# A change to a kernel

A Trainium2 kernel in raw Bass. Each change is traced through the code before it is run; then its result is given, and at the end why.

## The inputs

From the reference program:

~~~python
kernel_name = 'mk_gps_d1_gnn_r8_930cc9'
~~~

The reference program's inputs, by name, type and shape:

~~~text
x: float32 [1250, 512]
src: int32 [41250]
dst: int32 [41250]
edge_weight: float32 [41250]
L0_gnn_W: float32 [512, 512]
L0_gnn_alpha: float32 []
L0_mix_W_qkv: float32 [512, 1536]
L0_mix_random_matrix: float32 [64, 32]
L0_mix_W_out: float32 [512, 512]
L0_mix_b_out: float32 [512]
L0_ffn_gate_w: float32 [8, 512]
L0_ffn_gate_b: float32 [8]
L0_ffn_w1: float32 [8, 512, 2048]
L0_ffn_b1: float32 [8, 2048]
L0_ffn_w2: float32 [8, 2048, 512]
L0_ffn_b2: float32 [8, 512]
~~~

## The kernel

This version passes the check below. Parts that the changes do not touch are left out, as marked.

~~~python
from contextlib import ExitStack
import concourse.bass as bass
from concourse import mybir
ALU = mybir.AluOpType
ACT = mybir.ActivationFunctionType
AX_X = mybir.AxisListType.X
F32 = mybir.dt.float32
F32R = mybir.dt.float32r
BF16 = mybir.dt.bfloat16
I32 = mybir.dt.int32
U32 = mybir.dt.uint32
P = 128
class Chain:
    def __init__(self, eng, sem):
        self.eng, self.sem, self.n = eng, sem, 0
    def __call__(self, ins):
        ins.then_inc(self.sem, 1)
        self.n += 1
        self.eng.wait_ge(self.sem, self.n)
class Region:
    def __init__(self, nc, start):
        self.nc, self.at = nc, -(-start // 32) * 32
    def __call__(self, name, shape, dt=F32):
        t = self.nc.alloc_sbuf_tensor_at(name, shape, dt, offset=self.at)
        size = mybir.dt.size(dt)
        for n in shape[1:]:
            size *= n
        self.at += -(-size // 32) * 32
        assert self.at <= self.nc.sbuf_usable_end, (name, self.at, self.nc.sbuf_usable_end)
        return t
def ds(start, size):
    return bass.ds(start, size)
def gps_layer(nc, x, src, dst, edge_weight, gnn_W, gnn_alpha, W_qkv, R_feat, W_out, b_out,
              gate_w, gate_b, w1, b1, w2, b2, out):
    N, D = x.shape
    E = src.shape[0]
    HD, FD = R_feat.shape
    NH = D // HD
    NE, _, HID = w1.shape
    TOPK = 2
    CAP = int(1.2 * N / NE)
    EPS = 1e-5
    TP = 125
    T = N // TP
    KD = D // P
    NF = NH * FD
    assert T * TP == N and TOPK == 2
    GC, WIN = 5, 26
    GE = GC * P
    FULL = E // GE
    TAIL = E - FULL * GE
    KEYS = T * WIN
    RING = 2
    PSR = 3
    GPI = 6
    TURNS = -(-E // (GE * GPI))
    G = TURNS * GPI
    assert GPI % RING == 0 and GPI % PSR == 0 and TURNS == T + 1 and 0 < TAIL and FULL < G
    NWIN = -(-N // WIN)
    AW = max(NWIN * WIN, N + WIN)
    SLOTS = 188
    SB = 96
    BLOCKS = (slice(0, SB), slice(SB, SLOTS))
    ROWS = 2 * SB
    TRASH = NE * ROWS
    HT = HID // P
    CH = 4
    NCH = HT // CH
    NP = 2 * NCH
    WR = 4
    LEAD = WR - 1
    assert SLOTS >= CAP and CH == KD and WR == NCH
    xg_rows = nc.dram_tensor("xg_rows", (TRASH + TOPK * N, D), F32, kind="Internal").ap()
    y_rows = nc.dram_tensor("y_rows", (NE * ROWS, D), F32, kind="Internal").ap()
    ctx = ExitStack()
    with ctx:
        def sem(name):
            return ctx.enter_context(nc.semaphore(name))
        bank = [ctx.enter_context(nc.psum_tensor(f"bank{i}", [P, 512], F32)) for i in range(8)]
        keep = Region(nc, nc.sbuf_base)
        X = keep("X", [TP, T + 1, D])
# ... lines 82 to 95 left out
        zero_c = keep("zero_c", [P, 1])
        lg = keep("lg", [TP, T, NE])
        eps_c = keep("eps_c", [TP, 1])
        scat_idx = keep("scat_idx", [TP, TOPK * T], U32)
# ... lines 100 to 102 left out
        A = graph("A", [TP, T, AW])
# ... lines 104 to 117 left out
        KV = graph("KV", [P, 2, 260])
        shared = graph.at
        H_hi = graph("H_hi", [TP, T, D], F32R)
        QT = graph("QT", [P, 2, N])
        Wo_hi = Region(nc, graph.at)("Wo_hi", [P, KD, D], F32R)
        xnT = graph("xnT", [P, KD, TP])
        V = graph("V", [TP, D])
# ... lines 125 to 130 left out
        wcat_at = graph.at
# ... lines 132 to 169 left out
        zero_rows = first("zero_rows", [SB, D])
# ... lines 171 to 181 left out
        moe = Region(nc, keep.at)
        raw = moe("raw", [P, WR, CH, 512])
        parts = moe("parts", [P, WR, 2, CH, 512], F32R)
        over_ = moe.at
        shp = [TP, T, NE]
        flat = [TP, T * NE]
# ... lines 188 to 191 left out
        cmp_gt = moe("cmp_gt", [TP, T * NE, NE])
        cmp_eq = moe("cmp_eq", [TP, T * NE, NE])
        lower_e = moe("lower_e", [TP, NE, NE])
        rank = moe("rank", flat)
        earlier = moe("earlier", flat)
        is_k = moe("is_k", [TP, TOPK, T * NE])
        routed = moe("routed", flat)
        wm = moe("wm", flat)
# ... lines 200 to 210 left out
        room = moe("room", [TP, 2, NE])
        fits = moe("fits", [TP, 2, T * NE])
        sel = moe("sel", flat, BF16)
        first_row = moe("first_row", flat)
        slot = moe("slot", [TP, 2, T * NE])
        p_sel = moe("p_sel", flat)
        trash = moe("trash", [TP, TOPK * T])
# ... lines 218 to 222 left out
        rows2 = Region(nc, wcat_at)
        xn2 = rows2("xn2", [TP, T, D])
        em = Region(nc, over_)
        xg = em("xg", [SB, 2, D])
        xgT = em("xgT", [P, KD, 2 * SLOTS], F32R)
        yT = em("yT", [P, KD, SLOTS])
        y_cross = em("y_cross", [P, KD, SLOTS])
        y = em("y", [SB, 2, D])
        hid = em("hid", [P, HT, 2 * SLOTS], F32R)
        pre = em("pre", [P, 4, SLOTS])
        gel = em("gel", [P, 4, SLOTS])
        got_low = em("got_low", [TP, T, D])
        cm = Region(nc, keep.at)
        got = cm("got", [TP, T, D])
        res = cm("res", [TP, T, D])
        assert cm.at <= over_
# ... lines 239 to 242 left out
        xg_zeroed = sem("xg_zeroed")
# ... lines 244 to 262 left out
        route_consts = sem("route_consts"); route_step = sem("route_step"); exp_ready = sem("exp_ready")
        over_ready = sem("over_ready"); over_out = sem("over_out"); srch_step = sem("srch_step")
        mask_ready = sem("mask_ready"); rank_out = sem("rank_out"); idx_ready = sem("idx_ready")
        gath_ready = sem("gath_ready"); scattered = sem("scattered")
        raw_in = [sem(f"raw_in{i}") for i in range(WR)]
        w_hi_ready = sem("w_hi_ready"); w_lo_ready = sem("w_lo_ready"); w_end_hi = sem("w_end_hi"); w_end_ready = sem("w_end_ready"); piece_out = sem("piece_out")
        xg_in = sem("xg_in"); xgT_out = sem("xgT_out"); x_hi_ready = sem("x_hi_ready"); x_lo_ready = sem("x_lo_ready")
# ... lines 270 to 276 left out
        EDGE_STEPS, EXP_AT, GEN_STEPS, SRCH, ROUNDS, ROUNDS_TURN = 8, 2, 8, 8, 15, 5
        S_QKT, S_EDGE = 0, 2 * KD
        S_MAP = S_EDGE + 7
        S_GT = S_MAP + 4
        S_SMALL = S_GT + KD
        N_SETUP = S_SMALL + 1
        block = ctx.enter_context(nc.Block())
        def bc(ap, shape):
            return ap.to_broadcast(shape)
        def row3(t):
            return t[:, :].rearrange("g (c p) -> g c p", c=GC)
        @block.sync
        def _(sp):
            sp.wait_ge(rows_zeroed, 1)
            for row, vec in ((row_src, src), (row_dst, dst), (row_w, edge_weight)):
                sp.dma_start(row[0:FULL, :], vec[0:FULL * GE].rearrange("(g e) -> g e", e=GE)).then_inc(edges_in, 16)
                sp.dma_start(row[FULL:FULL + 1, 0:TAIL], vec[FULL * GE:E].rearrange("(a e) -> a e", a=1)).then_inc(edges_in, 16)
            sp.dma_start(raw_qk[:], W_qkv[:, 0:2 * D].rearrange("(k p) n -> p k n", p=P)).then_inc(qk_in, 16)
            sp.wait_ge(consts_made, 1)
            for j in range(2):
                sp.dma_start(Rbd[j * HD:(j + 1) * HD, j * FD:(j + 1) * FD], R_feat).then_inc(r_in, 16)
            for p in (slice(0, 112), slice(112, TP)):
                sp.dma_start(X[p, 0:T, :], x.rearrange("(t p) d -> p t d", p=TP)[p]).then_inc(x_in, 16)
            sp.dma_start(raw_g[:], gnn_W.rearrange("(k p) n -> p k n", p=P)).then_inc(g_in, 16)
            sp.dma_start(Wcat[:, :, D:2 * D], W_qkv[:, 2 * D:3 * D].rearrange("(k p) n -> p k n", p=P)).then_inc(v_in, 16)
            sp.dma_start(Wo[:], W_out.rearrange("(k p) n -> p k n", p=P)).then_inc(wo_in, 16)
            sp.dma_start(bo_all[:], b_out.partition_broadcast(TP)).then_inc(bo_in, 16)
            sp.dma_start(xg_rows[0:TRASH, :].rearrange("(b p) d -> p b d", p=SB),
                         bc(zero_rows[:, :].unsqueeze(1), [SB, TRASH // SB, D])).then_inc(xg_zeroed, 16)
            sp.wait_ge(x2_ready, T)
            def load_piece(e, c):
                if c < NCH:
                    part = w1[ds(e, 1), :, c * 512:(c + 1) * 512].rearrange("e (k p) h -> p (e k) h", p=P)
                else:
                    part = w2[ds(e, 1), (c - NCH) * 512:(c - NCH + 1) * 512, :].rearrange("e (j p) d -> p (e j) d", p=P)
                sp.dma_start(raw[:, c % WR], part).then_inc(raw_in[c % WR], 16)
            def load_xg(e):
                sp.dma_start(xg[:], xg_rows[ds(e * ROWS, ROWS), :].rearrange("(c p) d -> p c d", p=SB)).then_inc(xg_in, 16)
            def store_y(e):
                sp.wait_ge(y_ready, 2 * e + 4)
                sp.dma_start(y_rows[ds(e * ROWS, ROWS), :].rearrange("(c p) d -> p c d", p=SB), y[:]).then_inc(y_stored, 16)
            def expert(e, first, last_one):
                if not last_one:
                    sp.wait_ge(xgT_out, e * 2 + 2)
                    load_xg(e + 1)
                for c in range(NP):
                    ahead = c + LEAD + WR
                    if not last_one or ahead < NP:
                        sp.wait_ge(w_lo_ready, e * NP + (c + LEAD + 1))
                        sp.wait_ge(w_end_ready, e * NP + (c + LEAD + 1))
                        load_piece(e + ahead // NP, ahead % NP)
                    if c == 1 and not first:
                        store_y(e - 1)
            for c in range(WR):
                load_piece(0, c)
            sp.wait_ge(scattered, 16 * TOPK * T)
            sp.wait_ge(xg_zeroed, 16)
            sp.wait_ge(gath_ready, 1)
            load_xg(0)
            for c in range(LEAD):
                sp.wait_ge(w_lo_ready, c + 1)
                sp.wait_ge(w_end_ready, c + 1)
                load_piece(0, WR + c)
            expert(0, True, False)
            with sp.Fori(1, NE - 1) as e:
                expert(e, False, False)
            expert(NE - 1, False, True)
            store_y(NE - 1)
            for t in range(T):
                sp.wait_ge(res_ready, t + 1)
                sp.dma_start(out[t * TP:(t + 1) * TP, :], res[:, t, :]).then_inc(stored, 16)
            sp.wait_ge(stored, 16 * T)
        @block.gpsimd
        def _(pool):
# ... lines 351 to 358 left out
            g.memset(Rbd[:], 0.0).then_inc(consts_made, 1)
            pool.wait_ge(consts_made, 1)
            g.affine_select(out=ident[:], in_=ident[:], compare_op=ALU.not_equal, fill=1.0, base=0,
                            pattern=[[-1, P]], channel_multiplier=1).then_inc(ident_made, 1)
            g.affine_select(out=valid[:], in_=valid[:], compare_op=ALU.is_gt, fill=0.0, base=E,
                            pattern=[[-1, GE]], channel_multiplier=-GE).then_inc(consts_made, 1)
            g.iota(iota_r[:], [[1, P]], base=0, channel_multiplier=0, allow_small_or_imprecise_dtypes=True)
            g.iota(iota_k[:], [[1, KEYS]], base=0, channel_multiplier=0, allow_small_or_imprecise_dtypes=True)
# ... lines 367 to 373 left out
            g.memset(tri_b[:], 1.0).then_inc(consts_made, 1)
            pool.wait_ge(consts_made, 3)
            g.affine_select(out=tri_b[:], in_=tri_b[:], compare_op=ALU.is_gt, fill=0.0, base=0,
                            pattern=[[1, TP]], channel_multiplier=-1).then_inc(consts_made, 1)
            g.memset(A[:], 0.0).then_inc(A_step, 1)
            def distances(gi, s):
                g.tensor_tensor(away[:, s], bc(iota_k[:, :].unsqueeze(1), [P, GC, KEYS]),
                                bc(col_key[:, ds(gi, 1), :].rearrange("p a c -> p (a c)").unsqueeze(2), [P, GC, KEYS]),
                                ALU.subtract).then_inc(away_ready, 1)
            pool.wait_ge(act_setup, S_MAP)
            for s in range(RING):
                distances(s, s)
            with pool.Fori(1, G // RING) as n:
                for s in range(RING):
                    pool.wait_ge(key_ready, n * RING + (s + 1 - RING))
                    distances(n * RING + s, s)
            pool.wait_ge(x2_ready, T)
            g.memset(lower_e[:], 1.0).then_inc(route_consts, 1)
            pool.wait_ge(route_consts, 1)
            g.affine_select(out=lower_e[:], in_=lower_e[:], compare_op=ALU.is_gt, fill=0.0, base=0,
                            pattern=[[1, NE], [-1, NE]], channel_multiplier=0).then_inc(route_consts, 1)
            g.iota(first_row[:], [[0, T], [ROWS, NE]], base=0, channel_multiplier=0, allow_small_or_imprecise_dtypes=True)
            g.iota(trash[:], [[N, TOPK], [TP, T]], base=TRASH, channel_multiplier=1,
                   allow_small_or_imprecise_dtypes=True).then_inc(route_consts, 1)
            pool.wait_ge(idx_ready, 1)
            pool.wait_ge(xn2_kept, T)
            pool.wait_ge(xg_zeroed, 16)
            for t in range(T):
                for k in range(TOPK):
                    g.indirect_dma_start(out=xg_rows, out_offset=bass.IndirectOffsetOnAxis(ap=scat_idx[:, k * T + t:k * T + t + 1], axis=0),
                                         in_=xn2[:, t, :], in_offset=None).then_inc(scattered, 16)
            with pool.Fori(0, NE * NP // WR) as n:
                for c in range(WR):
                    pool.wait_ge(w_hi_ready, (n * WR + c) * (CH - 1) + 1)
                    g.tensor_tensor(parts[:, c, 0, CH - 1, :], raw[:, c, CH - 1, :], bc(zero_c[:, 0:1], [P, 512]), ALU.add).then_inc(w_end_hi, 1)
                    pool.wait_ge(w_hi_ready, (n * WR + c) * (CH - 1) + (CH - 1))
                    g.tensor_tensor(parts[:, c, 1, CH - 2, :], raw[:, c, CH - 2, :], parts[:, c, 0, CH - 2, :].bitcast(F32), ALU.subtract)
                    pool.wait_ge(w_end_hi, n * WR + (c + 1))
                    g.tensor_tensor(parts[:, c, 1, CH - 1, :], raw[:, c, CH - 1, :], parts[:, c, 0, CH - 1, :].bitcast(F32),
                                    ALU.subtract).then_inc(w_end_ready, 1)
            pool.wait_ge(gath_ready, 1)
            def gather(to, k, t, rows):
                return g.indirect_dma_start(out=to, out_offset=None, in_=rows,
                                            in_offset=bass.IndirectOffsetOnAxis(ap=gath_idx[:, k * T + t:k * T + t + 1], axis=0))
            pool.wait_ge(y_stored, 16 * NE)
            for t in range(T):
                gather(got_low[:, t, :], 0, t, y_rows[0:(NE - 1) * ROWS, :]).then_inc(got_low_in[2 * t // T], 16)
            pool.wait_ge(y_stored, 16 * (NE + 1))
            for t in range(T):
                gather(got[:, t, :], 1, t, y_rows).then_inc(got_in[t], 16)
        @block.tensor
        def _(pe):
            mm, tr = nc.tensor.matmul, nc.tensor.transpose
            def begin(k):
                if k >= 8:
                    pe.wait_ge(act_setup, k - 7)
                return bank[k % 8]
# ... lines 431 to 473 left out
            PT, PA, PB, PKV, PKS = bank[3], bank[4], bank[5], bank[6], bank[7]
            def products(ps, slot):
                for j in range(GC):
                    for part in range(2):
                        last = mm(ps[:, 0:KEYS], src_w[:, slot, j, part * P:(part + 1) * P], key1h[:, slot, j, :],
                                  start=(j == 0 and part == 0), stop=(j == GC - 1 and part == 1))
                return last
            def group(gi, s):
                pe.wait_ge(src_ready, gi + 1)
                pe.wait_ge(key_ready, gi + 1)
                products(bank[s % PSR], s % RING).then_inc(grp_out, 1)
            def tile_work(i, first):
                G_ = lambda s: group(i * GPI + s, s)
# ... lines 487 to 492 left out
                def project(ps, cols, ks):
                    for k in ks:
                        last = mm(ps, xnT[:, k, :], Wcat[:, k, cols], start=(k == 0), stop=(k == KD - 1))
                    return last
# ... lines 497 to 534 left out
            PZ, PN, PG, PM, PX, PL = bank[4], bank[5], bank[0], bank[1], bank[2], bank[7]
            SPLIT = ((0, 0), (0, 1), (1, 0))
            def gate(t):
                for k in range(KD):
                    last = mm(PL[0:TP, 0:NE], xn2T[:, k, :], gwT[:, k, :], start=(k == 0), stop=(k == KD - 1))
                last.then_inc(gate_out, 1)
            def turn_xn2(t):
                pe.wait_ge(xn2_ready, t + 1)
                for k in range(KD):
                    last = tr(PX[:, k * TP:(k + 1) * TP], xn2_t[:, k * P:(k + 1) * P], ident[0:TP, 0:TP])
                last.then_inc(xn2T_out, 1)
# ... lines 546 to 591 left out
            def ranks(ps, mask):
                mm(ps[0:TP, 0:T * NE], tri_b[:], mask[:], start=True, stop=False, skip_group_check=True)
                for s in range(1, T):
                    last = mm(ps[0:TP, s * NE:T * NE], ones_b[:], mask[:, 0:(T - s) * NE], start=False,
                              stop=(s == T - 1), skip_group_check=True)
                last.then_inc(rank_out, 1)
# ... lines 598 to 602 left out
            PH, PX, PO = (bank[0], bank[1], bank[4]), (bank[2], bank[3]), (*bank[5:8], bank[4])
            WIDE = max(SLOTS, 256)
            def turn_in(e):
                pe.wait_ge(xg_in, (e + 1) * 16)
                for h in range(2):
                    for k in range(2):
                        for c in range(2):
                            n = BLOCKS[c].stop - BLOCKS[c].start
                            o = k * SLOTS + c * SB
                            last = tr(PX[h][:, o:o + n], xg[0:n, c, (2 * h + k) * P:(2 * h + k + 1) * P], ident[0:n, 0:n])
                    last.then_inc(xgT_out, 1)
            def turn_out(e):
                pe.wait_ge(yT_ready, e + 1)
                for c in range(2):
                    for d in range(KD):
                        last = tr(PX[c][0:BLOCKS[c].stop - BLOCKS[c].start, d * P:(d + 1) * P], yT[:, d, BLOCKS[c]], ident[:])
                    last.then_inc(y_out, 1)
            def split_product(ps, slot, row, col, moving, start, stop):
                cols = slice(col * P, (col + 1) * P)
                mm(ps[:, 0:2 * SLOTS], parts[:, slot, 0, row, cols], moving, start=start, stop=False, skip_group_check=True)
                return mm(ps[:, 0:WIDE], parts[:, slot, 1, row, cols], moving[:, 0:WIDE], start=False, stop=stop,
                          skip_group_check=True)
            def expert(e, first, last_one):
                for c in range(NP):
                    pe.wait_ge(w_lo_ready, e * NP + (c + 1))
                    pe.wait_ge(w_end_ready, e * NP + (c + 1))
                    if c == 0:
                        pe.wait_ge(x_hi_ready, e * 2 + 2)
                        pe.wait_ge(x_lo_ready, e * 2 + 2)
                    if c == NP - 1 and not last_one:
                        pe.wait_ge(y_ready, e * 2 + 2)
                        turn_in(e + 1)
                    for j in range(CH):
                        if c < NCH:
                            q = CH * c + j
                            pe.wait_ge(pre_ready, e * HT + (q + 1))
                            if q == 2 and not first:
                                pe.wait_ge(yT_ready, e)
                            for k in range(KD):
                                last = split_product(PH[q % 3], c % WR, k, j, xgT[:, k, :], k == 0, k == KD - 1)
                            last.then_inc(hid_out, 1)
                        else:
                            q = CH * (c - NCH) + j
                            if q % 2 == 0:
                                pe.wait_ge(hid_lo_ready, e * (HT // 2) + (q // 2 + 1))
                            for d in range(KD):
                                if q == 0 and d == KD - 1:
                                    pe.wait_ge(pre_ready, e * HT + (HT + 2))
                                last = split_product(PO[d], c % WR, j, d, hid[:, q, :], q == 0, q == HT - 1)
                    if c >= NCH:
                        last.then_inc(piece_out, 1)
                    if c == 0 and not first:
                        turn_out(e - 1)
# ... lines 656 to 662 left out
        def _(act):
# ... lines 664 to 669 left out
            def take(k):
                act.wait_ge(pe_setup, k + 1)
                return bank[k % 8]
            def square(gi, s):
                act.wait_ge(away_ready, gi + 1)
                av(away[:, s % RING], away[:, s % RING], ACT.Square).then_inc(square_ready, 1)
            def one_hot(gi, s, free=None):
                act.wait_ge(square_ready, gi + 1)
                if free is not None:
                    act.wait_ge(grp_out, free)
                av(key1h[:, s % RING], away[:, s % RING], ACT.Relu, bias=1.0, scale=-1.0).then_inc(key_ready, 1)
# ... lines 681 to 709 left out
            PT, PA, PB, PKV, PKS = bank[3], bank[4], bank[5], bank[6], bank[7]
            def ahead(i, s, last_turn=False):
                gi = i * GPI
                if not last_turn or s + 1 < GPI:
                    one_hot(gi + (s + 1), s + 1, gi + (s + 1))
                if not last_turn or s + 2 < GPI:
                    square(gi + (s + 2), s + 2)
# ... lines 717 to 742 left out
            PG, PX = bank[0], bank[2]
# ... lines 744 to 747 left out
            def at_hi(t, half):
                tiles = slice(half * T // 2, (half + 1) * T // 2)
                av(At[:, 0, tiles, :], A[:, tiles, ds(t * TP, TP)], ACT.Copy).then_inc(at_hi_ready, 1)
            def std2(t):
                act.wait_ge(x2_ready, t + 1)
                av(sd2[:], stats[:, 1, 1:2], ACT.Sqrt, bias=eps_c[:]).then_inc(std2_done, 1)
            def take_xn2(t):
                act.wait_ge(xn2_ready, t + 1)
                av(xn2[:, ds(t, 1), :].rearrange("p a d -> p (a d)"), xn2_t[:], ACT.Copy).then_inc(xn2_kept, 1)
                act.wait_ge(xn2T_out, t + 1)
                av(xn2T[:], PX[:, 0:KD * TP].rearrange("p (k t) -> p k t", k=KD), ACT.Copy).then_inc(xn2T_ready, 1)
# ... lines 759 to 788 left out
            PH, PX, PO = (bank[0], bank[1], bank[4]), (bank[2], bank[3]), (*bank[5:8], bank[4])
            def split_hi(e, c, j):
                if j == CH - 1:
                    return
                if j == 0:
                    act.wait_ge(raw_in[c % WR], (e * (NP // WR) + (c // WR + 1)) * 16)
                    if c < NCH:
                        act.wait_ge(piece_out, e * NCH + (c + 1))
                    else:
                        act.wait_ge(hid_out, e * HT + CH * (c - NCH + 1))
                av(parts[:, c % WR, 0, j, :], raw[:, c % WR, j, :], ACT.Copy).then_inc(w_hi_ready, 1)
            def x_hi(e):
                for h in range(2):
                    act.wait_ge(xgT_out, e * 2 + (h + 1))
                    av(xgT[:, 2 * h:2 * h + 2, 0:SLOTS], PX[h][:, 0:2 * SLOTS].rearrange("p (k c) -> p k c", k=2), ACT.Copy).then_inc(x_hi_ready, 1)
            def cross_y(e):
                act.wait_ge(piece_out, e * NCH + 2 * NCH)
                for d in range(KD):
                    av(y_cross[:, d, :], PO[d][:, SLOTS:2 * SLOTS], ACT.Identity, bias=b2T[:, ds(e * KD + d, 1)]).then_inc(y_cross_ready, 1)
            def take_y(e):
                act.wait_ge(y_out, e * 2 + 1)
                act.wait_ge(y_stored, (e + 1) * 16)
                av(y[:, 0, :], PX[0][0:SB, :], ACT.Copy).then_inc(y_ready, 1)
            def expert(e, first, last_one):
                if not first:
                    cross_y(e - 1)
                for c in range(NP):
                    for j in range(CH):
                        q = CH * c + j
                        if not last_one or c + LEAD < NP:
                            split_hi(e + (c + LEAD) // NP, (c + LEAD) % NP, j)
                        if c < NCH and j % 2 == 1:
                            two = slice(q % 4 - 1, q % 4 + 1)
                            for b in (q - 1, q):
                                act.wait_ge(pre_ready, e * HT + (b + 4))
                                gelu = av(gel[:, b % 4, :], pre[:, b % 4, :], ACT.Gelu, bias=b1T[:, ds(e * HT + b, 1)])
                            gelu.then_inc(gelu_done, 1)
                            act.wait_ge(gelu_done, e * (HT // 2) + (q // 2 + 1))
                            av(hid[:, q - 1:q + 1, 0:SLOTS], gel[:, two, :], ACT.Copy).then_inc(hid_hi_ready, 1)
                    if c == 1 and not first:
                        take_y(e - 1)
                    if c == NP - 1 and not last_one:
                        x_hi(e + 1)
# ... lines 832 to 835 left out
            for c in range(LEAD):
                for j in range(CH):
                    split_hi(0, c, j)
            x_hi(0)
            expert(0, True, False)
            with act.Fori(1, NE - 1) as e:
                expert(e, False, False)
# ... lines 843 to 846 left out
        def _(dve):
# ... lines 848 to 878 left out
            PT, PA, PB = bank[3], bank[4], bank[5]
            def wait_apart(sem, value):
                dve.wait_ge(sem, value)
                dve.sem_inc(waited_apart, 1)
            def sources(gi, slot):
                for j in range(GC):
                    last = v.scalar_tensor_tensor(
                        out=src_w[:, slot, j, :].rearrange("p (a k) -> p a k", a=2),
                        in0=bc(iota_r[:, :].unsqueeze(1), [P, 2, P]),
                        scalar=col_r[:, ds(gi, 1), j],
                        in1=bc(col_w[:, ds(gi, 1), j, :].rearrange("p a w -> p (a w)").unsqueeze(2), [P, 2, P]),
                        op0=ALU.is_equal, op1=ALU.mult)
                return last
            def add_group(gi, s):
                at = dve.value_load(first_dst[0:1, ds(gi, 1)], min_val=0, max_val=N - 1)
                dve.wait_ge(grp_out, gi + 2)
                dve.wait_ge(A_step, gi + 1)
                win = A[:, :, ds(at, WIN)]
                v.tensor_tensor(win, win, bank[s % PSR][0:TP, 0:KEYS].rearrange("p (b w) -> p b w", b=T), ALU.add).then_inc(A_step, 1)
            dve.wait_ge(act_setup, S_MAP)
            dve.wait_ge(edge_step, EDGE_STEPS)
            def norm_tile(i):
                v.tensor_scalar(xn[:], X[:, ds(i, 1), :].rearrange("p a d -> p (a d)"), mv[:, ds(i, 1), 0], rstd[:, ds(i, 1)],
                                ALU.subtract, ALU.mult).then_inc(xn_ready, 1)
# ... lines 903 to 947 left out
                        def link(ins):
                            k[0] += 1
                            ins.then_inc(gen_step, 1)
                            dve.wait_ge(gen_step, n * GEN_STEPS + k[0])
# ... lines 952 to 968 left out
            PZ, PN, PM, PL = bank[4], bank[5], bank[1], bank[7]
# ... lines 970 to 972 left out
            def at_lo(t, half):
                dve.wait_ge(at_hi_ready, t * 2 + (half + 1))
                tiles = slice(half * T // 2, (half + 1) * T // 2)
                v.tensor_tensor(At[:, 1, tiles, :], A[:, tiles, ds(t * TP, TP)], At[:, 0, tiles, :].bitcast(F32),
                                ALU.subtract).then_inc(at_lo_ready, 1)
            def norm2(t):
                dve.wait_ge(std2_done, t + 1)
                v.reciprocal(rstd2[:], sd2[:]).then_inc(rstd2_ready, 1)
                dve.wait_ge(rstd2_ready, t + 1)
                v.tensor_scalar(xn2_t[:], X[:, ds(t, 1), :].rearrange("p a d -> p (a d)"), stats[:, 1, 0:1], rstd2[:],
                                ALU.subtract, ALU.mult).then_inc(xn2_ready, 1)
            def logits(t):
                dve.wait_ge(gate_out, t + 1)
                v.tensor_tensor(lg[:, ds(t, 1), :].rearrange("p a e -> p (a e)"), PL[0:TP, 0:NE], gate_b_all[:], ALU.add).then_inc(lg_ready, 1)
# ... lines 987 to 1026 left out
            st = Chain(dve, route_step)
            def tv(ap):
                return ap.rearrange("p (t e) -> p t e", e=NE)
            dve.wait_ge(lg_ready, T)
# ... lines 1031 to 1044 left out
            st(v.tensor_tensor(c4(cmp_eq), c4(cmp_eq), bc(lower_e[:, :, :].unsqueeze(1), [TP, T, NE, NE]), ALU.mult))
            st(v.tensor_tensor(cmp_gt[:], cmp_gt[:], cmp_eq[:], ALU.add))
            st(v.tensor_reduce(rank[:], cmp_gt[:], AX_X, ALU.add))
            v.tensor_scalar(is_k[:, 0, :], rank[:], 0.0, None, ALU.is_equal)
            v.tensor_scalar(is_k[:, 1, :], rank[:], 1.0, None, ALU.is_equal)
            st(v.tensor_scalar(routed[:], rank[:], float(TOPK), None, ALU.is_lt))
            st(v.tensor_tensor(wm[:], routed[:], prf, ALU.mult))
            st(v.scalar_tensor_tensor(out=wm[:], in0=routed[:], scalar=-1.0, in1=wm[:], op0=ALU.add, op1=ALU.add))
            v.memset(thr[:], 0)
# ... lines 1054 to 1059 left out
            with dve.Fori(0, ROUNDS // ROUNDS_TURN) as n:
                for r in range(ROUNDS_TURN):
                    k = [0]
                    def link(ins, wait=True):
                        k[0] += 1
                        ins.then_inc(srch_step, 1)
                        if wait:
                            dve.wait_ge(srch_step, n * (SRCH * ROUNDS_TURN) + (SRCH * r + k[0]))
                    v.tensor_tensor(over[:, :, :].rearrange("p j (t e) -> p j t e", e=NE), bc(tv(wm[:, :]).unsqueeze(1), [TP, 3, T, NE]),
                                    bc(cand[:, :, :].bitcast(F32).unsqueeze(2), [TP, 3, T, NE]), ALU.is_ge).then_inc(over_ready, 1)
                    link(v.tensor_tensor(thr[:], thr[:], more[:], ALU.bitwise_or), wait=False)
                    link(v.tensor_scalar(bits[:], bits[:], 2, None, ALU.logical_shift_right))
                    link(v.tensor_scalar(next_bits[:], bits[:], 2, None, ALU.logical_shift_right))
                    link(v.tensor_tensor(next_cand[:], next_bits[:], bc(thr[:, :].unsqueeze(1), [TP, 3, NE]), ALU.bitwise_or), wait=False)
                    dve.wait_ge(over_out, n * ROUNDS_TURN + (r + 1))
                    link(v.tensor_reduce(n_over[:], bank[0][0:TP, 0:3 * T * NE].rearrange("p (j t e) -> p j e t", j=3, t=T), AX_X, ALU.add))
# ... lines 1076 to 1081 left out
            thr_b = bc(thr[:, :].bitcast(F32).unsqueeze(1), shp)
            v.tensor_tensor(tv(above[:, :]), tv(wm[:, :]), thr_b, ALU.is_gt).then_inc(mask_ready, 1)
            v.tensor_tensor(tv(tied[:, :]), tv(wm[:, :]), thr_b, ALU.is_equal).then_inc(mask_ready, 1)
            dve.wait_ge(rank_out, 1)
            st(v.tensor_reduce(room[:, 0, :], bank[1][0:TP, 0:T * NE].rearrange("p (t e) -> p e t", t=T), AX_X, ALU.add))
# ... lines 1087 to 1089 left out
            st(v.tensor_tensor(fits[:, 1, :], fits[:, 0, :], tied[:], ALU.mult))
            v.tensor_tensor(sel[:], fits[:, 1, :], above[:], ALU.add).then_inc(mask_ready, 1)
            dve.wait_ge(mask_ready, 3)
            dve.wait_ge(rank_out, 3)
            st(v.tensor_tensor(slot[:, 0, :], bank[3][0:TP, 0:T * NE], first_row[:], ALU.add))
            st(v.tensor_tensor(slot[:, 1, :], slot[:, 0, :], sel[:], ALU.mult))
            kf = [TP, TOPK, T * NE]
            v.tensor_tensor(pick[:, 0], is_k[:], bc(slot[:, 1:2, :], kf), ALU.mult)
            st(v.tensor_tensor(pick[:, 1], is_k[:], bc(sel[:, :].unsqueeze(1), kf), ALU.mult))
            pk = lambda i: pick[:, i].rearrange("p k (t e) -> p (k t) e", e=NE)
            v.tensor_reduce(slot_k[:], pk(0), AX_X, ALU.add)
# ... lines 1101 to 1103 left out
            st(v.tensor_tensor(scat_f[:, 1, :], scat_f[:, 0, :], slot_k[:], ALU.add))
            v.tensor_copy(scat_idx[:], scat_f[:, 1, :]).then_inc(idx_ready, 1)
            PH, PX, PO = (bank[0], bank[1], bank[4]), (bank[2], bank[3]), (*bank[5:8], bank[4])
            def split_lo(e, c, j):
                if j < CH - 2:
                    dve.wait_ge(w_hi_ready, (e * NP + c) * (CH - 1) + (j + 1))
                    low = v.tensor_tensor(parts[:, c % WR, 1, j, :], raw[:, c % WR, j, :], parts[:, c % WR, 0, j, :].bitcast(F32), ALU.subtract)
                    if j == CH - 3:
                        low.then_inc(w_lo_ready, 1)
            def x_lo(e):
                for h in range(2):
                    dve.wait_ge(x_hi_ready, e * 2 + (h + 1))
                    k = slice(2 * h, 2 * h + 2)
                    v.tensor_tensor(xgT[:, k, SLOTS:], PX[h][:, 0:2 * SLOTS].rearrange("p (k c) -> p k c", k=2),
                                    xgT[:, k, 0:SLOTS].bitcast(F32), ALU.subtract).then_inc(x_lo_ready, 1)
            def hid_lo(e, q):
                dve.wait_ge(hid_hi_ready, e * (HT // 2) + (q // 2 + 1))
                v.tensor_tensor(hid[:, q:q + 2, SLOTS:], gel[:, q % 4:q % 4 + 2, :], hid[:, q:q + 2, 0:SLOTS].bitcast(F32),
                                ALU.subtract).then_inc(hid_lo_ready, 1)
            def add_y(e):
                dve.wait_ge(piece_out, e * NCH + 2 * NCH)
                for d in range(KD):
                    dve.wait_ge(y_cross_ready, e * KD + (d + 1))
                    last = v.tensor_tensor(yT[:, d, :], PO[d][:, 0:SLOTS], y_cross[:, d, :], ALU.add)
                last.then_inc(yT_ready, 1)
            def take_y(e):
                dve.wait_ge(y_out, e * 2 + 2)
                dve.wait_ge(y_stored, (e + 1) * 16)
                v.tensor_copy(y[0:SLOTS - SB, 1, :], PX[1][0:SLOTS - SB, :]).then_inc(y_ready, 1)
            def expert(e, first, last_one):
                if not first:
                    add_y(e - 1)
                for c in range(NP):
                    for j in range(CH):
                        q = CH * c + j
                        if c < NCH:
                            dve.wait_ge(hid_out, e * HT + (q + 1))
                            v.tensor_reduce(pre[:, q % 4, :], PH[q % 3][:, 0:2 * SLOTS].rearrange("p (a s) -> p s a", a=2),
                                            AX_X, ALU.add).then_inc(pre_ready, 1)
                        if c < NCH and j == 3:
                            hid_lo(e, q - 3)
                        if 0 < c <= NCH and j == 0:
                            hid_lo(e, q - 2)
                        if j > 0 and (not last_one or c + LEAD < NP):
                            split_lo(e + (c + LEAD) // NP, (c + LEAD) % NP, j - 1)
                    if c == 1 and not first:
                        take_y(e - 1)
                    if c == NP - 1 and not last_one:
                        x_lo(e + 1)
            for c in range(LEAD):
                for j in range(CH):
                    split_lo(0, c, j)
            v.tensor_tensor(p_sel[:], prf, sel[:], ALU.mult)
            st(v.tensor_tensor(c4(cmp_gt), bc(tv(routed[:, :]).unsqueeze(2), [TP, T, NE, NE]),
                               bc(lower_e[:, :, :].unsqueeze(1), [TP, T, NE, NE]), ALU.mult))
            st(v.tensor_reduce(earlier[:], cmp_gt[:], AX_X, ALU.add))
            for k in range(TOPK):
                last = v.scalar_tensor_tensor(out=is_k[:, k, :], in0=earlier[:], scalar=float(k), in1=routed[:],
                                              op0=ALU.is_equal, op1=ALU.mult)
            st(last)
            v.tensor_tensor(pick[:, 0], is_k[:], bc(slot[:, 1:2, :], kf), ALU.mult)
            st(v.tensor_tensor(pick[:, 2], is_k[:], bc(p_sel[:, :].unsqueeze(1), kf), ALU.mult))
            v.tensor_reduce(comb_w[:], pk(2), AX_X, ALU.add)
            st(v.tensor_reduce(slot_k[:], pk(0), AX_X, ALU.add))
            v.tensor_copy(gath_idx[:], slot_k[:]).then_inc(gath_ready, 1)
            x_lo(0)
            v.memset(y[:], 0.0)
# ... lines 1171 to 1174 left out
            def add_low(half):
                dve.wait_ge(got_low_in[half], 16 * T // 2)
                for t in range(half * T // 2, (half + 1) * T // 2):
                    last = v.scalar_tensor_tensor(out=X[:, t, :], in0=got_low[:, t, :], scalar=comb_w[:, t:t + 1], in1=X[:, t, :],
                                                  op0=ALU.mult, op1=ALU.add)
                last.then_inc(part_ready, 1)
# ... lines 1181 to 1189 left out
_INS = ['x', 'src', 'dst', 'edge_weight', 'L0_gnn_W', 'L0_gnn_alpha', 'L0_mix_W_qkv', 'L0_mix_random_matrix',
        'L0_mix_W_out', 'L0_mix_b_out', 'L0_ffn_gate_w', 'L0_ffn_gate_b', 'L0_ffn_w1', 'L0_ffn_b1', 'L0_ffn_w2',
        'L0_ffn_b2']
_OUTS = [((1250, 512), 'float32')]
def kernel(**inputs):
# ... lines 1195 to 1200 left out
    for name in _INS:
# ... lines 1202 to 1205 left out
        args.append(nc.dram_tensor(f"in_{name}_dram", a.shape, _mybir.dt.from_np(a.dtype), kind="ExternalInput").ap())
    for i, (shape, dtype) in enumerate(_OUTS):
        dt = _mybir.dt.from_np(_np.dtype(dtype))
        args.append(nc.dram_tensor(f"out_{i}_dram", shape, dt, kind="ExternalOutput").ap())
# ... lines 1210 to 1214 left out
~~~

## The check

Each version is built for the chip and then run in the instruction-level simulator with its race detector on. The run must end, and the outputs must be finite and agree with the reference within bounds. A version can fail by a data race, a semaphore race, a deadlock, NaN or inf, wrong values, a read of memory that it has not written, or a refusal by the build. The simulator fills memory that was never written with NaN and refuses most reads of bytes that still belong to an earlier tile. The race detector takes semaphore waits and drains, with what follows from them, as order. Queue order serves between TensorE's matmuls and transposes, except in the row-tile case below; on another engine it does not order a compute instruction's write after an earlier compute instruction's read, whatever the distance. It also counts as data races, when nothing orders them, two engines on one PSUM bank and 32-partition quadrant, reads included; two matmuls from different row tiles of one tiling mode into one bank and quadrant; and two Pool instructions in which different Q7 cores both read or both write the same 16 partitions, the cores being counted from each operand's start partition. A wait on an engine's compute instruction covers its earlier compute instructions. Most reads of SBUF or PSUM bytes last written under another tensor's name are refused, padding included.

## Change 1, to the kernel above

~~~diff
--- before.py
+++ after.py
@@ -62,7 +62,7 @@
     SB = 96
     BLOCKS = (slice(0, SB), slice(SB, SLOTS))
     ROWS = 2 * SB
-    TRASH = NE * ROWS
+    TRASH = TOPK * N
     HT = HID // P
     CH = 4
     NCH = HT // CH
@@ -70,7 +70,7 @@
     WR = 4
     LEAD = WR - 1
     assert SLOTS >= CAP and CH == KD and WR == NCH
-    xg_rows = nc.dram_tensor("xg_rows", (TRASH + TOPK * N, D), F32, kind="Internal").ap()
+    xg_rows = nc.dram_tensor("xg_rows", (TRASH + NE * ROWS, D), F32, kind="Internal").ap()
     y_rows = nc.dram_tensor("y_rows", (NE * ROWS, D), F32, kind="Internal").ap()
     ctx = ExitStack()
     with ctx:
@@ -193,7 +193,8 @@
         cmp_eq = moe("cmp_eq", [TP, T * NE, NE])
         lower_e = moe("lower_e", [TP, NE, NE])
         rank = moe("rank", flat)
-        earlier = moe("earlier", flat)
+        counts = moe("counts", [TP, 3, T, 4 + NE])
+        earlier = moe("earlier", shp)
         is_k = moe("is_k", [TP, TOPK, T * NE])
         routed = moe("routed", flat)
         wm = moe("wm", flat)
@@ -211,7 +212,8 @@
         room = moe("room", [TP, 2, NE])
         fits = moe("fits", [TP, 2, T * NE])
         sel = moe("sel", flat, BF16)
-        first_row = moe("first_row", flat)
+        first_row = moe("first_row", [TP, 2, T * NE])
+        slot_back = moe("slot_back", flat)
         slot = moe("slot", [TP, 2, T * NE])
         p_sel = moe("p_sel", flat)
         trash = moe("trash", [TP, TOPK * T])
@@ -223,15 +225,17 @@
         rows2 = Region(nc, wcat_at)
         xn2 = rows2("xn2", [TP, T, D])
         em = Region(nc, over_)
-        xg = em("xg", [SB, 2, D])
         xgT = em("xgT", [P, KD, 2 * SLOTS], F32R)
         yT = em("yT", [P, KD, SLOTS])
         y_cross = em("y_cross", [P, KD, SLOTS])
         y = em("y", [SB, 2, D])
+        pre = em("pre", [P, 4, SLOTS])
+        assert em.at <= wcat_at
+        got_low = Region(nc, wcat_at)("got_low", [TP, T, D])
+        em = Region(nc, rows2.at)
         hid = em("hid", [P, HT, 2 * SLOTS], F32R)
-        pre = em("pre", [P, 4, SLOTS])
         gel = em("gel", [P, 4, SLOTS])
-        got_low = em("got_low", [TP, T, D])
+        xg = em("xg", [SB, 2, D])
         cm = Region(nc, keep.at)
         got = cm("got", [TP, T, D])
         res = cm("res", [TP, T, D])
@@ -263,7 +267,8 @@
         route_consts = sem("route_consts"); route_step = sem("route_step"); exp_ready = sem("exp_ready")
         over_ready = sem("over_ready"); over_out = sem("over_out"); srch_step = sem("srch_step")
         mask_ready = sem("mask_ready"); rank_out = sem("rank_out"); idx_ready = sem("idx_ready")
-        gath_ready = sem("gath_ready"); scattered = sem("scattered")
+        pads_zeroed = sem("pads_zeroed"); routed_ready = sem("routed_ready"); count_step = sem("count_step"); is_k_ready = sem("is_k_ready")
+        gath_ready = sem("gath_ready"); scattered_low = sem("scattered_low"); scattered_high = sem("scattered_high")
         raw_in = [sem(f"raw_in{i}") for i in range(WR)]
         w_hi_ready = sem("w_hi_ready"); w_lo_ready = sem("w_lo_ready"); w_end_hi = sem("w_end_hi"); w_end_ready = sem("w_end_ready"); piece_out = sem("piece_out")
         xg_in = sem("xg_in"); xgT_out = sem("xgT_out"); x_hi_ready = sem("x_hi_ready"); x_lo_ready = sem("x_lo_ready")
@@ -301,8 +306,8 @@
             sp.dma_start(Wcat[:, :, D:2 * D], W_qkv[:, 2 * D:3 * D].rearrange("(k p) n -> p k n", p=P)).then_inc(v_in, 16)
             sp.dma_start(Wo[:], W_out.rearrange("(k p) n -> p k n", p=P)).then_inc(wo_in, 16)
             sp.dma_start(bo_all[:], b_out.partition_broadcast(TP)).then_inc(bo_in, 16)
-            sp.dma_start(xg_rows[0:TRASH, :].rearrange("(b p) d -> p b d", p=SB),
-                         bc(zero_rows[:, :].unsqueeze(1), [SB, TRASH // SB, D])).then_inc(xg_zeroed, 16)
+            sp.dma_start(xg_rows[TRASH:, :].rearrange("(b p) d -> p b d", p=SB),
+                         bc(zero_rows[:, :].unsqueeze(1), [SB, NE * ROWS // SB, D])).then_inc(xg_zeroed, 16)
             sp.wait_ge(x2_ready, T)
             def load_piece(e, c):
                 if c < NCH:
@@ -311,7 +316,7 @@
                     part = w2[ds(e, 1), (c - NCH) * 512:(c - NCH + 1) * 512, :].rearrange("e (j p) d -> p (e j) d", p=P)
                 sp.dma_start(raw[:, c % WR], part).then_inc(raw_in[c % WR], 16)
             def load_xg(e):
-                sp.dma_start(xg[:], xg_rows[ds(e * ROWS, ROWS), :].rearrange("(c p) d -> p c d", p=SB)).then_inc(xg_in, 16)
+                sp.dma_start(xg[:], xg_rows[ds(e * -ROWS + (TRASH + (NE - 1) * ROWS), ROWS), :].rearrange("(c p) d -> p c d", p=SB)).then_inc(xg_in, 16)
             def store_y(e):
                 sp.wait_ge(y_ready, 2 * e + 4)
                 sp.dma_start(y_rows[ds(e * ROWS, ROWS), :].rearrange("(c p) d -> p c d", p=SB), y[:]).then_inc(y_stored, 16)
@@ -329,14 +334,17 @@
                         store_y(e - 1)
             for c in range(WR):
                 load_piece(0, c)
-            sp.wait_ge(scattered, 16 * TOPK * T)
-            sp.wait_ge(xg_zeroed, 16)
-            sp.wait_ge(gath_ready, 1)
-            load_xg(0)
-            for c in range(LEAD):
+            def load_next(c):
                 sp.wait_ge(w_lo_ready, c + 1)
                 sp.wait_ge(w_end_ready, c + 1)
                 load_piece(0, WR + c)
+            load_next(0)
+            sp.wait_ge(xg_zeroed, 16)
+            sp.wait_ge(scattered_low, 16 * T)
+            load_xg(0)
+            for c in range(1, LEAD):
+                load_next(c)
+            sp.wait_ge(scattered_high, 16 * T)
             expert(0, True, False)
             with sp.Fori(1, NE - 1) as e:
                 expert(e, False, False)
@@ -392,25 +400,45 @@
             pool.wait_ge(route_consts, 1)
             g.affine_select(out=lower_e[:], in_=lower_e[:], compare_op=ALU.is_gt, fill=0.0, base=0,
                             pattern=[[1, NE], [-1, NE]], channel_multiplier=0).then_inc(route_consts, 1)
-            g.iota(first_row[:], [[0, T], [ROWS, NE]], base=0, channel_multiplier=0, allow_small_or_imprecise_dtypes=True)
-            g.iota(trash[:], [[N, TOPK], [TP, T]], base=TRASH, channel_multiplier=1,
+            g.iota(first_row[:, 0, :], [[0, T], [-ROWS, NE]], base=TRASH + (NE - 1) * ROWS, channel_multiplier=0,
+                   allow_small_or_imprecise_dtypes=True)
+            g.iota(first_row[:, 1, :], [[0, T], [ROWS, NE]], base=0, channel_multiplier=0, allow_small_or_imprecise_dtypes=True)
+            g.iota(trash[:], [[N, TOPK], [TP, T]], base=0, channel_multiplier=1,
                    allow_small_or_imprecise_dtypes=True).then_inc(route_consts, 1)
+            g.memset(counts[:], 0.0).then_inc(pads_zeroed, 1)
+            pool.wait_ge(pads_zeroed, 1)
+            pool.wait_ge(routed_ready, 1)
+            rt = routed[:, :].rearrange("p (t e) -> p t e", e=NE)
+            zeros = bc(zero_c[0:TP, :].unsqueeze(2), shp)
+            st = Chain(pool, count_step)
+            st(g.tensor_tensor(counts[:, 0, :, 4:], rt, zeros, ALU.add))
+            st(g.tensor_tensor(counts[:, 1, :, 4:], counts[:, 0, :, 4:], counts[:, 0, :, 3:3 + NE], ALU.add))
+            st(g.tensor_tensor(counts[:, 2, :, 4:], counts[:, 1, :, 4:], counts[:, 1, :, 2:2 + NE], ALU.add))
+            st(g.tensor_tensor(earlier[:], counts[:, 2, :, 4:], counts[:, 2, :, 0:NE], ALU.add))
+            st(g.tensor_tensor(earlier[:], earlier[:], rt, ALU.subtract))
+            k3 = lambda k: is_k[:, k, :].rearrange("p (t e) -> p t e", e=NE)
+            st(g.tensor_tensor(k3(1), earlier[:], rt, ALU.mult))
+            g.tensor_tensor(k3(0), rt, k3(1), ALU.subtract).then_inc(is_k_ready, 1)
             pool.wait_ge(idx_ready, 1)
             pool.wait_ge(xn2_kept, T)
             pool.wait_ge(xg_zeroed, 16)
-            for t in range(T):
-                for k in range(TOPK):
-                    g.indirect_dma_start(out=xg_rows, out_offset=bass.IndirectOffsetOnAxis(ap=scat_idx[:, k * T + t:k * T + t + 1], axis=0),
-                                         in_=xn2[:, t, :], in_offset=None).then_inc(scattered, 16)
-            with pool.Fori(0, NE * NP // WR) as n:
+            for k, done in enumerate((scattered_low, scattered_high)):
+                rows = xg_rows if k == 0 else xg_rows[0:TRASH + (NE - 1) * ROWS, :]
+                for t in range(T):
+                    g.indirect_dma_start(out=rows, out_offset=bass.IndirectOffsetOnAxis(ap=scat_idx[:, k * T + t:k * T + t + 1], axis=0),
+                                         in_=xn2[:, t, :], in_offset=None).then_inc(done, 16)
+            def split_end(n, c):
+                pool.wait_ge(w_hi_ready, (n * WR + c) * (CH - 1) + 1)
+                g.tensor_tensor(parts[:, c, 0, CH - 1, :], raw[:, c, CH - 1, :], bc(zero_c[:, 0:1], [P, 512]), ALU.add).then_inc(w_end_hi, 1)
+                pool.wait_ge(w_hi_ready, (n * WR + c) * (CH - 1) + (CH - 1))
+                g.tensor_tensor(parts[:, c, 1, CH - 2, :], raw[:, c, CH - 2, :], parts[:, c, 0, CH - 2, :].bitcast(F32), ALU.subtract)
+                pool.wait_ge(w_end_hi, n * WR + (c + 1))
+                g.tensor_tensor(parts[:, c, 1, CH - 1, :], raw[:, c, CH - 1, :], parts[:, c, 0, CH - 1, :].bitcast(F32),
+                                ALU.subtract).then_inc(w_end_ready, 1)
+            split_end(0, LEAD)
+            with pool.Fori(1, NE * NP // WR) as n:
                 for c in range(WR):
-                    pool.wait_ge(w_hi_ready, (n * WR + c) * (CH - 1) + 1)
-                    g.tensor_tensor(parts[:, c, 0, CH - 1, :], raw[:, c, CH - 1, :], bc(zero_c[:, 0:1], [P, 512]), ALU.add).then_inc(w_end_hi, 1)
-                    pool.wait_ge(w_hi_ready, (n * WR + c) * (CH - 1) + (CH - 1))
-                    g.tensor_tensor(parts[:, c, 1, CH - 2, :], raw[:, c, CH - 2, :], parts[:, c, 0, CH - 2, :].bitcast(F32), ALU.subtract)
-                    pool.wait_ge(w_end_hi, n * WR + (c + 1))
-                    g.tensor_tensor(parts[:, c, 1, CH - 1, :], raw[:, c, CH - 1, :], parts[:, c, 0, CH - 1, :].bitcast(F32),
-                                    ALU.subtract).then_inc(w_end_ready, 1)
+                    split_end(n, c)
             pool.wait_ge(gath_ready, 1)
             def gather(to, k, t, rows):
                 return g.indirect_dma_start(out=to, out_offset=None, in_=rows,
@@ -836,6 +864,8 @@
             for c in range(LEAD):
                 for j in range(CH):
                     split_hi(0, c, j)
+                av(parts[:, c, 0, CH - 1, :], raw[:, c, CH - 1, :], ACT.Copy).then_inc(w_end_hi, 1)
+            act.wait_ge(gath_ready, 1)
             x_hi(0)
             expert(0, True, False)
             with act.Fori(1, NE - 1) as e:
@@ -1045,9 +1075,8 @@
             st(v.tensor_tensor(c4(cmp_eq), c4(cmp_eq), bc(lower_e[:, :, :].unsqueeze(1), [TP, T, NE, NE]), ALU.mult))
             st(v.tensor_tensor(cmp_gt[:], cmp_gt[:], cmp_eq[:], ALU.add))
             st(v.tensor_reduce(rank[:], cmp_gt[:], AX_X, ALU.add))
-            v.tensor_scalar(is_k[:, 0, :], rank[:], 0.0, None, ALU.is_equal)
-            v.tensor_scalar(is_k[:, 1, :], rank[:], 1.0, None, ALU.is_equal)
-            st(v.tensor_scalar(routed[:], rank[:], float(TOPK), None, ALU.is_lt))
+            v.tensor_scalar(routed[:], rank[:], float(TOPK), None, ALU.is_lt).then_inc(routed_ready, 1)
+            dve.wait_ge(routed_ready, 1)
             st(v.tensor_tensor(wm[:], routed[:], prf, ALU.mult))
             st(v.scalar_tensor_tensor(out=wm[:], in0=routed[:], scalar=-1.0, in1=wm[:], op0=ALU.add, op1=ALU.add))
             v.memset(thr[:], 0)
@@ -1091,9 +1120,11 @@
             v.tensor_tensor(sel[:], fits[:, 1, :], above[:], ALU.add).then_inc(mask_ready, 1)
             dve.wait_ge(mask_ready, 3)
             dve.wait_ge(rank_out, 3)
-            st(v.tensor_tensor(slot[:, 0, :], bank[3][0:TP, 0:T * NE], first_row[:], ALU.add))
+            st(v.tensor_tensor(slot[:, 0, :], bank[3][0:TP, 0:T * NE], first_row[:, 0, :], ALU.add))
+            v.tensor_tensor(slot_back[:], bank[3][0:TP, 0:T * NE], first_row[:, 1, :], ALU.add)
             st(v.tensor_tensor(slot[:, 1, :], slot[:, 0, :], sel[:], ALU.mult))
             kf = [TP, TOPK, T * NE]
+            dve.wait_ge(is_k_ready, 1)
             v.tensor_tensor(pick[:, 0], is_k[:], bc(slot[:, 1:2, :], kf), ALU.mult)
             st(v.tensor_tensor(pick[:, 1], is_k[:], bc(sel[:, :].unsqueeze(1), kf), ALU.mult))
             pk = lambda i: pick[:, i].rearrange("p k (t e) -> p (k t) e", e=NE)
@@ -1153,14 +1184,12 @@
             for c in range(LEAD):
                 for j in range(CH):
                     split_lo(0, c, j)
+                for j in (CH - 2, CH - 1):
+                    dve.wait_ge(*((w_hi_ready, (c + 1) * (CH - 1)) if j == CH - 2 else (w_end_hi, c + 1)))
+                    low = v.tensor_tensor(parts[:, c, 1, j, :], raw[:, c, j, :], parts[:, c, 0, j, :].bitcast(F32), ALU.subtract)
+                low.then_inc(w_end_ready, 1)
             v.tensor_tensor(p_sel[:], prf, sel[:], ALU.mult)
-            st(v.tensor_tensor(c4(cmp_gt), bc(tv(routed[:, :]).unsqueeze(2), [TP, T, NE, NE]),
-                               bc(lower_e[:, :, :].unsqueeze(1), [TP, T, NE, NE]), ALU.mult))
-            st(v.tensor_reduce(earlier[:], cmp_gt[:], AX_X, ALU.add))
-            for k in range(TOPK):
-                last = v.scalar_tensor_tensor(out=is_k[:, k, :], in0=earlier[:], scalar=float(k), in1=routed[:],
-                                              op0=ALU.is_equal, op1=ALU.mult)
-            st(last)
+            st(v.tensor_tensor(slot[:, 1, :], slot_back[:], sel[:], ALU.mult))
             v.tensor_tensor(pick[:, 0], is_k[:], bc(slot[:, 1:2, :], kf), ALU.mult)
             st(v.tensor_tensor(pick[:, 2], is_k[:], bc(p_sel[:, :].unsqueeze(1), kf), ALU.mult))
             v.tensor_reduce(comb_w[:], pk(2), AX_X, ALU.add)
~~~

### Trace

1. Hunks in order.
 - `TRASH` becomes `TOPK * N`; `xg_rows` keeps its total and swaps its parts.
 - `counts`, `slot_back` are new; `earlier` becomes 3-D; `first_row` has two planes.
 - `em` is cut in two: `xgT, yT, y_cross, y, pre` at `over_`; `got_low` on `wcat_at`; `hid, gel, xg` at `rows2.at`.
 - New semaphores: `pads_zeroed`, `routed_ready`, `count_step`, `is_k_ready`, `scattered_low`, `scattered_high`.
 - SP: zeroing range, `load_xg` address, order of first loads.
 - Pool: iotas, prefix count, two scatter passes, `split_end`, loop from 1.
 - ACT: row 3 of pieces 0 to 2, then a wait on `gath_ready`.
 - DVE: `routed`, `slot_back`, lo rows 2 and 3 of pieces 0 to 2, shorter gather indices.

2. Numbers. T=10 and TP=125 give N=1250. `SLOTS >= CAP` and the 3-D shapes fit NE=8, with CAP=187. ROWS=192, NE*ROWS=1536, TRASH=2500, total 4036 as before. D=512, KD=4; NCH=WR=4, HT=16, NP=8.

3. DRAM addresses. Zeroing covers rows 2500 to 4035, 16 blocks of 96. `load_xg(0)` starts at 0+2500+1344=3844 and ends at 4036; e=1 gives 3652; e=7 gives 2500. `first_row[:, 0, :]` starts at 3844 and steps -192, so expert e gets the same base. Trash rows are k*1250+t*125+p, from 0 to 2499, apart from the slots. In the loop the address has a negative multiplier, but its value stays positive; whether the expression lowering objects cannot be read here.

4. Does the early `load_xg(0)` race the second scatter? It waits only for `scattered_low` at 160. The k=1 scatters use `xg_rows[0:TRASH + (NE - 1) * ROWS, :]`, rows 0 to 3843, while the load reads 3844 onward. A k=1 row belongs to the higher-numbered chosen expert, at least 1, so its index is at most 3652+187=3839. In bounds and disjoint. `load_xg(1)` comes in `expert(0)`, after `sp.wait_ge(scattered_high, 16 * T)`.

5. Prefix count. `counts` is zeroed whole and waited for. Plane 0 gets `routed` at columns 4 to 11; plane 1 adds columns 3 to 10 (shift 1); plane 2 adds 2 to 9 (shift 2); `earlier` adds 0 to 7 (shift 4). That is an inclusive sum; subtracting `rt` makes it exclusive. For routed experts 2 and 5, `earlier` is 0 at 2 and 1 at 5, so `k3(1)` marks 5 and `k3(0)` marks 2. Every dependent step is chained; all operands are F32 in SBUF starting at partition 0, legal for Pool and on matching cores. `zero_c` was already a Pool operand; its writer is left out.

6. Handshake: `routed` completes, `routed_ready` reaches 1, Pool counts, `is_k_ready` reaches 1, DVE waits before `pick`. DVE itself waits `routed_ready` before `wm`. Pool needs nothing later from DVE before `is_k_ready`, so there is no cycle.

7. Scatter and gather indices. Both use the same `is_k`, by expert order. Scattering uses `slot[:, 0, :]`; afterward `slot[:, 1, :]` becomes `slot_back * sel`, with bases e*192 matching `store_y`. Overwriting `slot[:, 1, :]` follows its `pick` readers through the chained `pick[:, 1]` and later `st` calls. `slot_back` has no increment of its own, but the next `st` covers it. The low expert is at most 6, inside the `got_low` slice.

8. PSUM bank 3 is read by `slot_back` and later written by `turn_in(0)`. The transposes wait `xg_in`, from a load after `scattered_low`, after `idx_ready`, which follows `slot_back` on DVE. Closed, since a wait on a DVE compute instruction covers the earlier compute ones.

9. Shared bytes at `over_`. `xgT` takes 6016 bytes over routing tensors from `over_` on, `cmp_gt` (2560) and `cmp_eq` (2560) among them. Could ACT's first write beat a routing reader? `x_hi(0)` now stands behind `act.wait_ge(gath_ready, 1)`, which follows DVE's routing work and, through `is_k_ready`, Pool's. `x_lo(0)` and the `y` memset follow `x_hi_ready`, hence the same point. `gath_idx` and `comb_w` are read later; their allocation is left out.

10. `xg` no longer lies on routing bytes: `hid` 24064 and `gel` 3008 come first, after the 20480 of `xn2`. So loading it before `gath_ready` is allowed; gate work on older tenants precedes `idx_ready`, and `zero_rows` is covered by `xg_zeroed`. `got_low` covers `xn2`; its gathers wait `y_stored` at 128, downstream of SP's `scattered_high` wait. The `over_` part is 6016+3008+3008+4096+3008=19136 bytes, asserted under `wcat_at`. The new routing names grow 2080 bytes; the visible and probable hidden ones sum to about 15 KiB. The graph layout under `counts` is not printed, nor is the upper total.

11. Weight pieces 0 to 2. ACT runs rows 0 to 2 (`w_hi_ready` 3, 6, 9) and row 3 (`w_end_hi` 1, 2, 3). DVE waits 3 and 1 for piece 0, 9 and 3 for piece 2, and raises `w_end_ready` to 3. `load_next(0)` refills `raw[:, 0]` after `w_lo_ready` 1 and `w_end_ready` 1: DVE's lo rows are done, and ACT's hi row was waited for through `w_end_hi`. No reader remains.

12. Can increments from two engines mix? Pool's `split_end(0, 3)` waits `w_hi_ready` 10, issued by ACT in `expert(0)`, after its three `w_end_hi` increments and after `gath_ready`, itself after DVE's three `w_end_ready` increments. So Pool's fourth of each is ordered last, and 4 is exactly its awaited value. The loop from n=1 asks 4*3+1=13 first; n=15, c=3 ends both semaphores at 64, the count that PE's last `w_end_ready` wait asks. Piece 4's Pool write to slot 0 follows ACT's `hid_out` wait of 4, so PE's reads of piece 0 are over.

13. Deadlock walk. ACT stops at `gath_ready`, but all DVE needs before it (`w_hi_ready` 9, `w_end_hi` 3) is already issued. SP's `load_next(0)` needs only DVE's first piece; scatters need `idx_ready`, `xn2_kept` and `xg_zeroed`, none behind SP's wait. `load_next(1)` and `load_next(2)` follow a load that Pool can always release. No cycle.

14. Weighing. No fault follows from the printed lines. The riskiest new access is the early `load_xg(0)` with `turn_in(0)`, closed by the sliced k=1 scatter and `act.wait_ge(gath_ready, 1)`. Residual doubt lies in the unprinted layout under `counts` and `xg`, and in the negative address expression. The forecast is a pass.

Verdict before the run: it passes the check (chance of passing: 81 in 100).

### Result

The version passed the check.

## Why change 1 passed

A near version failed with a data race:

~~~text
PsumBankConflict: PSUM bank conflict (core 0): PE WRITE(bank3) and the earlier DVE READ(bank3) both use PSUM bank 3, partitions 0-31, and nothing orders them: the earlier instruction is DVE instruction #833 and engine PE is only synchronized with DVE instructions through #823.
Prior Instruction I-4490 : DVE TensorTensor out=[dt.float32@slot_168_set:[[160, 125], [1, 80]]] in=[dt.float32@bank3_set:[[512, 125], [1, 80]], dt.float32@first_row_167_set+80:[[160, 125], [1, 80]]] op=AluOpType.add  update:S[route_step]++1
[cut]
~~~

From that version to this one:

~~~diff
--- before.py
+++ after.py
@@ -214,4 +214,5 @@
         sel = moe("sel", flat, BF16)
         first_row = moe("first_row", [TP, 2, T * NE])
+        slot_back = moe("slot_back", flat)
         slot = moe("slot", [TP, 2, T * NE])
         p_sel = moe("p_sel", flat)
@@ -229,8 +230,10 @@
         y_cross = em("y_cross", [P, KD, SLOTS])
         y = em("y", [SB, 2, D])
+        pre = em("pre", [P, 4, SLOTS])
+        assert em.at <= wcat_at
+        got_low = Region(nc, wcat_at)("got_low", [TP, T, D])
+        em = Region(nc, rows2.at)
         hid = em("hid", [P, HT, 2 * SLOTS], F32R)
-        pre = em("pre", [P, 4, SLOTS])
         gel = em("gel", [P, 4, SLOTS])
-        got_low = em("got_low", [TP, T, D])
         xg = em("xg", [SB, 2, D])
         cm = Region(nc, keep.at)
@@ -1119,4 +1122,5 @@
             dve.wait_ge(rank_out, 3)
             st(v.tensor_tensor(slot[:, 0, :], bank[3][0:TP, 0:T * NE], first_row[:, 0, :], ALU.add))
+            v.tensor_tensor(slot_back[:], bank[3][0:TP, 0:T * NE], first_row[:, 1, :], ALU.add)
             st(v.tensor_tensor(slot[:, 1, :], slot[:, 0, :], sel[:], ALU.mult))
             kf = [TP, TOPK, T * NE]
@@ -1186,6 +1190,5 @@
                 low.then_inc(w_end_ready, 1)
             v.tensor_tensor(p_sel[:], prf, sel[:], ALU.mult)
-            st(v.tensor_tensor(slot[:, 0, :], bank[3][0:TP, 0:T * NE], first_row[:, 1, :], ALU.add))
-            st(v.tensor_tensor(slot[:, 1, :], slot[:, 0, :], sel[:], ALU.mult))
+            st(v.tensor_tensor(slot[:, 1, :], slot_back[:], sel[:], ALU.mult))
             v.tensor_tensor(pick[:, 0], is_k[:], bc(slot[:, 1:2, :], kf), ALU.mult)
             st(v.tensor_tensor(pick[:, 2], is_k[:], bc(p_sel[:, :].unsqueeze(1), kf), ALU.mult))
~~~

The weakest place is PSUM bank 3. `ranks` results there are read by DVE, and `turn_in(0)` later transposes into the same bank, since `PX` is `(bank[2], bank[3])`. `load_xg(0)` now waits for `scattered_low` and no longer for `gath_ready`, so PE can start while DVE is still working towards `gath_idx`.

The line that keeps this right is `v.tensor_tensor(slot_back[:], bank[3][0:TP, 0:T * NE], first_row[:, 1, :], ALU.add)`. It takes the second, ascending-base sum out of PSUM before `scat_idx` raises `idx_ready`. The order then runs `idx_ready`, scatter, `scattered_low`, `load_xg(0)`, `xg_in`, `turn_in(0)`. The late step reads `slot_back` and `sel`, both in SBUF.

The near version made that sum late, after the weight splits, straight from `bank[3]` into `slot[:, 0, :]`. Its message names this DVE read of `bank3` with `first_row_167_set+80`, instruction #833, while PE is synchronized with DVE only through #823. The PE instruction's own text is cut; it is likely a `turn_in(0)` transpose.

The rule is in the PSUM page of the Trainium skill and in the message: two engines on one bank and quadrant need an order, a read against a write included.

On a chip. No chip run of this version is shown, and a pass in the simulator leaves that open.

The trace in hindsight. The forecast was right. Step 8 decided it: it placed `slot_back` before `idx_ready` and followed that to `xg_in`.

Step 14 is false where it says the early load with `turn_in(0)` is "closed by the sliced k=1 scatter and `act.wait_ge(gath_ready, 1)`". The first keeps DRAM rows apart and the second holds ACT, not PE; the near version's differing lines touch neither, and it failed. The `idx_ready` chain of step 8 closes it.

The recounted numbers hold: 3844, 3839, 19136, 2080, 10, 13, 64. The pass settles the doubts about the negative address expression and the layout under `counts` and `xg` for the build and simulator. The lines around PE's `turn_in(0)` call and that layout are left out.

To carry over. When a load is released earlier than before, list each late read of a PSUM bank that the consumer of that load overwrites, and check that the read precedes the increment that releases the load; a wait on another engine does not by itself hold TensorE back, only through a later signal that TensorE waits for, directly or along a chain.
